# A change to a kernel

A Trainium2 kernel in Tile. Each change is traced through the code before it is run; then its result is given, and at the end why.

## The inputs

From the reference program:

~~~python
kernel_name = 'mk_prb_d1_jaxref_r4_6372e9'
_drawn_inputs = setup_inputs
def setup_inputs(seed: int=0):
    np.random.seed(seed)
    _w = jnp.asarray
    def _L0_attn_setup():
        import jax, jax.numpy as jnp
        import numpy as np
        EMBED_DIM = 256
        NUM_HEADS = 16
        HEAD_DIM = EMBED_DIM // NUM_HEADS
        NUM_FEATS = 64
        YAT_EPS = 0.1
        BATCH = 4
        SEQ = 1024
        def _spherical_features(x, projection):
            x_norm = x / (jnp.linalg.norm(x, axis=-1, keepdims=True) + 1e-08)
            proj = jnp.einsum('bhsd,hfd->bhsf', x_norm, projection)
            return jax.nn.relu(proj) + YAT_EPS
        key = jax.random.key(seed)
        ks = jax.random.split(key, 6)
        s = 1.0 / np.sqrt(EMBED_DIM)
        return {'x': jax.random.normal(ks[0], (BATCH, SEQ, EMBED_DIM), jnp.float32), 'Wq': jax.random.normal(ks[1], (EMBED_DIM, EMBED_DIM), jnp.float32) * s, 'bq': jnp.zeros((EMBED_DIM,), jnp.float32), 'Wk': jax.random.normal(ks[2], (EMBED_DIM, EMBED_DIM), jnp.float32) * s, 'bk': jnp.zeros((EMBED_DIM,), jnp.float32), 'Wv': jax.random.normal(ks[3], (EMBED_DIM, EMBED_DIM), jnp.float32) * s, 'bv': jnp.zeros((EMBED_DIM,), jnp.float32), 'Wo': jax.random.normal(ks[4], (EMBED_DIM, EMBED_DIM), jnp.float32) * s, 'bo': jnp.zeros((EMBED_DIM,), jnp.float32), 'projection': jax.random.normal(ks[5], (NUM_HEADS, NUM_FEATS, HEAD_DIM), jnp.float32)}
    _L0_attn_in = _L0_attn_setup()
    def _L0_ffn_setup():
        import jax, jax.numpy as jnp
        import numpy as np
        NUM_EXPERTS = 8
        TOP_K = 2
        CAP_RATIO = 1.25
        INIT_STD = 0.02
        key = jax.random.key(seed)
        k1, k2, k3, k4 = jax.random.split(key, 4)
        B, T, H, F = (4, 512, 256, 1024)
        x = jax.random.normal(k1, (B, T, H), jnp.float32)
        router_w = jax.random.normal(k2, (NUM_EXPERTS, H), jnp.float32) * INIT_STD
        w1 = jax.random.normal(k3, (NUM_EXPERTS, H, F), jnp.float32) * INIT_STD
        w2 = jax.random.normal(k4, (NUM_EXPERTS, F, H), jnp.float32) * INIT_STD
        return {'x': x, 'router_w': router_w, 'w1': w1, 'w2': w2}
    _L0_ffn_in = _L0_ffn_setup()
    _d = {'L0_attn_x': _L0_attn_in['x'], 'L0_attn_Wq': _L0_attn_in['Wq'], 'L0_attn_bq': _L0_attn_in['bq'], 'L0_attn_Wk': _L0_attn_in['Wk'], 'L0_attn_bk': _L0_attn_in['bk'], 'L0_attn_Wv': _L0_attn_in['Wv'], 'L0_attn_bv': _L0_attn_in['bv'], 'L0_attn_Wo': _L0_attn_in['Wo'], 'L0_attn_bo': _L0_attn_in['bo'], 'L0_attn_projection': _L0_attn_in['projection'], 'L0_ffn_router_w': _L0_ffn_in['router_w'], 'L0_ffn_w1': _L0_ffn_in['w1'], 'L0_ffn_w2': _L0_ffn_in['w2']}
    _x0 = _d['L0_attn_x']
    _d['L0_attn_x'] = jax.random.normal(jax.random.fold_in(jax.random.key(seed), 1), (8, 1024, 256), dtype=_x0.dtype)
    del _x0
    return _d
def setup_inputs(seed=0):
    import zlib
    import numpy as np
    out = dict(_drawn_inputs(seed))
    spreads = {'L0_attn_bq': (0.0, 0.8),
     'L0_attn_bk': (0.0, 0.8),
     'L0_attn_bv': (0.0, 0.1),
     'L0_attn_bo': (0.0, 0.1)}
    factors = {'L0_attn_Wq': 5.889, 'L0_attn_Wk': 5.289, 'L0_attn_Wv': 2.89, 'L0_attn_projection': 8.0}
    for name, (base, spread) in spreads.items():
        noise = np.random.default_rng([zlib.crc32(name.encode()), seed]).standard_normal(out[name].shape)
        drawn = base * np.exp(spread * noise) if base else spread * noise
        out[name] = jnp.asarray(drawn.astype(out[name].dtype))
    for name, factor in factors.items():
        out[name] = (out[name] * factor).astype(out[name].dtype)
    return out
~~~

## The kernel

This version passes the check below.

~~~python
from contextlib import ExitStack
import concourse.bass as bass
import concourse.tile as tile
from concourse.ap import dram_disjoint_views
from concourse import mybir
from concourse.masks import make_identity
from concourse._compat import with_exitstack
F32 = mybir.dt.float32
F32R = mybir.dt.float32r
BF16 = mybir.dt.bfloat16
I32 = mybir.dt.int32
AF = mybir.ActivationFunctionType
ALU = mybir.AluOpType
AX = mybir.AxisListType
P = 128
B, S, D = 8, 1024, 256
NTOK = B * S
H, HD, NF = 16, 16, 64
E, FF = 8, 1024
CAP = int(1.25 * NTOK * 2 / E) + 1
TPE = -(-CAP // P)
SLOTS = TPE * P
TPH = 4
HB = NTOK // (TPH * P)
QKV_N = 3 * D + E
RT = 8
NV1 = 10
NKP = 3
KACT = True
QDVE = False
NFC = FF // P
MBLOCKS = [(0, 4), (4, 4), (8, 4), (12, 4), (16, 4), (20, 1)]
SKEW = 2
@with_exitstack
def kernel_body(
    ctx: ExitStack,
    tc: tile.TileContext,
    x: bass.AP,
    Wq: bass.AP,
    bq: bass.AP,
    Wk: bass.AP,
    bk: bass.AP,
    Wv: bass.AP,
    bv: bass.AP,
    Wo: bass.AP,
    bo: bass.AP,
    proj: bass.AP,
    router_w: bass.AP,
    w1: bass.AP,
    w2: bass.AP,
    out: bass.AP,
):
    nc = tc.nc
    xf = x.rearrange("b s d -> (b s) d")
    dram = ctx.enter_context(tc.tile_pool(name="dram", bufs=1, space=bass.MemoryType.DRAM))
    xn_d = dram.tile([NTOK + P, D], F32, name="xn_d")
    tbl = dram.tile([E * SLOTS, 2], I32, name="tbl")
    const = ctx.enter_context(tc.tile_pool(name="const", bufs=1))
    ident = const.tile([P, P], F32, name="ident")
    make_identity(nc, ident)
    cnt_f = const.tile([P, E], F32, name="cnt_f")
    nc.vector.memset(cnt_f, 0.0)
    def split(dst_hi, dst_lo, src, neg=False, hi_eng=None):
        sc = -1.0 if neg else 1.0
        nc.scalar.mul(dst_hi, src, sc)
        if neg:
            nc.vector.scalar_tensor_tensor(
                dst_lo, src, -1.0, dst_hi.bitcast(F32), ALU.mult, ALU.subtract
            )
        else:
            nc.vector.tensor_tensor(dst_lo, src, dst_hi.bitcast(F32), ALU.subtract)
    with ExitStack() as actx:
        ac = actx.enter_context(tc.tile_pool(name="ac", bufs=1))
        pst = actx.enter_context(tc.tile_pool(name="pst", bufs=2, space=bass.MemoryType.PSUM))
        psm = actx.enter_context(tc.tile_pool(name="psm", bufs=5, space=bass.MemoryType.PSUM))
        pskv = actx.enter_context(tc.tile_pool(name="pskv", bufs=1, space=bass.MemoryType.PSUM))
        nc.scalar.preload_act_table_set("natural_log_exp_and_others")
        tblv = dram_disjoint_views(tbl, 2 * RT)
        whi = ac.tile([P, 2, QKV_N], F32R, name="whi")
        wlo = ac.tile([P, 2, QKV_N], F32R, name="wlo")
        wohi = ac.tile([P, 2, D], F32R, name="wohi")
        wolo = ac.tile([P, 2, D], F32R, name="wolo")
        bbc = ac.tile([P, 2 * D], F32, name="bbc")
        bobc = ac.tile([P, D], F32, name="bobc")
        phi = ac.tile([P, 4, D], F32R, name="phi")
        plo = ac.tile([P, 4, D], F32R, name="plo")
        c01 = ac.tile([P, 1], F32, name="c01")
        nc.vector.memset(c01, 0.1)
        ufull = ac.tile([P, P], BF16, name="ufull")
        nc.vector.memset(ufull, 1.0)
        ustr = ac.tile([P, P], BF16, name="ustr")
        nc.gpsimd.memset(ustr, 0.0)
        nc.gpsimd.affine_select(
            ustr, ustr, pattern=[[-1, P]], compare_op=ALU.is_ge, fill=1.0, base=0, channel_multiplier=1
        )
        wexp = ac.tile([P, RT, E], F32, name="wexp")
        with tc.tile_pool(name="ini", bufs=1) as ini:
            tinit = ini.tile([P, E * TPE, 2], I32, name="tinit")
            nc.gpsimd.memset(tinit, 0)
            nc.gpsimd.iota(tinit[:, :, 0], pattern=[[0, E * TPE]], base=NTOK, channel_multiplier=1)
            nc.sync.dma_start(
                tbl.rearrange("(e p t) c -> p e t c", e=E, p=P),
                tinit.rearrange("p (e t) c -> p e t c", e=E),
            )
            zrow = ini.tile([P, D], F32, name="zrow")
            nc.gpsimd.memset(zrow, 0.0)
            nc.sync.dma_start(xn_d[NTOK : NTOK + P, :], zrow)
            nc.sync.dma_start(out[NTOK : NTOK + P, :], zrow)
            wexp_i = ini.tile([P, RT, E], I32, name="wexp_i")
            nc.gpsimd.iota(wexp_i, pattern=[[0, RT], [-1, E]], base=E, channel_multiplier=0)
            nc.vector.tensor_copy(wexp, wexp_i)
            wst = ini.tile([P, 2, QKV_N], F32, name="wst")
            for i, w in enumerate((Wq, Wk, Wv)):
                nc.scalar.dma_start(wst[:, :, i * D : (i + 1) * D], w.rearrange("(k p) n -> p k n", p=P))
            wost = ini.tile([P, 2, D], F32, name="wost")
            nc.scalar.dma_start(wost, Wo.rearrange("(k p) n -> p k n", p=P))
            for i, bvec in enumerate((bq, bk)):
                nc.scalar.dma_start(bbc[:, i * D : (i + 1) * D], bvec.partition_broadcast(P))
            nc.scalar.dma_start(bobc, bo.partition_broadcast(P))
            rwt = ini.tile([E, D], F32, name="rwt")
            nc.scalar.dma_start(rwt, router_w)
            prs = ini.tile([NF, 4, 2, 64], F32, name="prs")
            for r in range(2):
                for s in range(4):
                    nc.scalar.dma_start(
                        prs[:, s, r, :].rearrange("f (i d) -> f i d", d=HD),
                        proj[4 * s : 4 * s + 4].rearrange("h f d -> f h d"),
                    )
            for k in range(2):
                pt = pst.tile([P, 512], F32, tag="tr", name="ptr")
                nc.tensor.transpose(pt[:, :E], rwt[:, k * P : (k + 1) * P], ident[:E, :E])
                nc.vector.tensor_copy(wst[:, k, 3 * D :], pt[:, :E])
            for k in range(2):
                split(whi[:, k, :], wlo[:, k, :], wst[:, k, :])
            split(wohi, wolo, wost, neg=True)
            bvc = ini.tile([P, 2], F32, name="bvc")
            nc.scalar.dma_start(bvc, bv.rearrange("(k p) -> p k", p=P), allow_slow_non_contiguous=True)
            bvf = ini.tile([P, 2, P], F32, name="bvf")
            nc.vector.tensor_copy(bvf, bvc.unsqueeze(2).to_broadcast([P, 2, P]))
            pbv = psm.tile([P, 512], F32, tag="mm", name="pbv")
            for k in range(2):
                nc.tensor.matmul(pbv[:, :D], bvf[:, k, :], wost[:, k, :], start=k == 0, stop=k == 1)
            nc.vector.tensor_tensor(bobc, bobc, pbv[:, :D], ALU.add)
            msk = ini.tile([P, 4], F32, name="msk")
            mi = ini.tile([P, 4], I32, name="mi")
            nc.gpsimd.iota(mi, pattern=[[0, 4]], base=0, channel_multiplier=1)
            mi2 = ini.tile([P, 4], I32, name="mi2")
            nc.gpsimd.iota(mi2, pattern=[[1, 4]], base=0, channel_multiplier=0)
            nc.vector.tensor_scalar(mi, mi, 63, 4, ALU.bitwise_and, ALU.logical_shift_right)
            nc.vector.tensor_tensor(msk, mi, mi2, ALU.is_equal)
            for s in range(4):
                pt = pst.tile([P, 512], F32, tag="tr", name="ptp")
                nc.tensor.transpose(pt[:, :NF], prs[:, s].rearrange("f r c -> f (r c)"), ident[:NF, :NF])
                pf = ini.tile([P, 4, NF], F32, name="pf", bufs=2)
                nc.vector.tensor_tensor(
                    pf,
                    pt[:, :NF].unsqueeze(1).to_broadcast([P, 4, NF]),
                    msk.unsqueeze(2).to_broadcast([P, 4, NF]),
                    ALU.mult,
                )
                split(
                    phi[:, s, :].rearrange("p (i f) -> p i f", f=NF),
                    plo[:, s, :].rearrange("p (i f) -> p i f", f=NF),
                    pf,
                )
        wk = actx.enter_context(tc.tile_pool(name="wk", bufs=2))
        v1s = [ac.tile([P, H, 32], F32, name=f"v1_{i}") for i in range(NV1)]
        for v1 in v1s:
            nc.gpsimd.memset(v1, 0.0)
            nc.gpsimd.memset(v1[:, :, 16:17], 1.0)
        kps = [ac.tile([P, H, NF + 1], F32, name=f"kp_{i}") for i in range(NKP)]
        for kp in kps:
            nc.gpsimd.memset(kp[:, :, NF : NF + 1], 1.0)
        nums = [ac.tile([P, 8, 32], F32, name=f"num_{i}") for i in range(2)]
        dens = [ac.tile([P, 8, 32], F32, name=f"den_{i}") for i in range(2)]
        for i in range(2):
            nc.gpsimd.memset(nums[i], 0.0)
            nc.gpsimd.memset(dens[i], 0.0)
        def rsqrt(dst, v, n, tag):
            l = wk.tile([P, n], F32, tag=tag + "l", name="rs_l")
            nc.scalar.activation(l, v, AF.Ln)
            r = wk.tile([P, n], F32, tag=tag + "r", name="rs_r")
            nc.scalar.activation(r, l, AF.Exp, scale=-0.5)
            t = wk.tile([P, n], F32, tag=tag + "t", name="rs_t")
            nc.vector.tensor_tensor(t, r, r, ALU.mult)
            nc.vector.scalar_tensor_tensor(t, t, -0.5, v, ALU.mult, ALU.mult)
            nc.vector.scalar_tensor_tensor(dst, t, 1.5, r, ALU.add, ALU.mult)
        qts = {}
        kvp = {}
        nds = {}
        lgs = {}
        qks = {}
        lns = {}
        xns = {}
        def tiles(ap, hb):
            return ap[hb * TPH * P : (hb + 1) * TPH * P, :].rearrange("(t p) d -> p t d", p=P)
        def stage_l(hb):
            xt = wk.tile([P, TPH, D], F32, tag="xt", name="xt")
            nc.sync.dma_start(xt, tiles(xf, hb))
            st = wk.tile([P, TPH, 6], F32, tag="st", name="st")
            mv = wk.tile([P, TPH, 2], F32, tag="mv", name="mv")
            for t in range(TPH):
                nc.vector.bn_stats(st[:, t, :], xt[:, t, :])
                nc.vector.bn_aggr(mv[:, t, :], st[:, t, :])
            ve = wk.tile([P, TPH], F32, tag="ve", name="ve")
            nc.vector.tensor_scalar(ve, mv[:, :, 1], 1e-5, None, ALU.add)
            rstd = wk.tile([P, TPH], F32, tag="rstd", name="rstd", bufs=6)
            rsqrt(rstd, ve, TPH, "ln")
            nmr = wk.tile([P, TPH], F32, tag="nmean", name="nmean", bufs=6)
            nc.vector.scalar_tensor_tensor(nmr, mv[:, :, 0], -1.0, rstd, ALU.mult, ALU.mult)
            lns[hb] = rstd, nmr
            xn = wk.tile([P, TPH, D], F32, tag="xn", name="xn")
            for t in range(TPH):
                nc.scalar.activation(
                    xn[:, t, :], xt[:, t, :], AF.Identity, bias=nmr[:, t : t + 1], scale=rstd[:, t : t + 1]
                )
            nc.sync.dma_start(tiles(xn_d, hb), xn)
            xns[hb] = xn
            yield 1
        def stage_a(hb):
            b, hh = divmod(hb, 2)
            xn = xns.pop(hb)
            qk = wk.tile([P, TPH, 2 * D], F32, tag="qk", name="qk", bufs=3)
            if hh == 0:
                lgs[b] = wk.tile([P, RT, E], F32, tag="lg", name="lg")
            lg = lgs[b]
            ss = wk.tile([P, TPH, 2 * H], F32, tag="ss", name="ss")
            for tp in range(TPH // 2):
                pt = pst.tile([P, 2, 2, P], F32, tag="tr", name="px")
                for k in range(2):
                    for i in range(2):
                        nc.tensor.transpose(pt[:, k, i, :], xn[:, 2 * tp + i, k * P : (k + 1) * P], ident)
                xhi = wk.tile([P, 2, 2, P], F32R, tag="xhi", name="xhi")
                xlo = wk.tile([P, 2, 2, P], F32R, tag="xlo", name="xlo")
                split(xhi, xlo, pt)
                yield 0.4
                for i in range(2):
                    t = 2 * tp + i
                    pqk = psm.tile([P, 512], F32, tag="mm", name="pqk")
                    pv = psm.tile([P, 512], F32, tag="mm", name="pv")
                    n = 0
                    for k in range(2):
                        for a, w in ((xhi, whi), (xhi, wlo), (xlo, whi)):
                            nc.tensor.matmul(pqk, a[:, k, i, :], w[:, k, 0:512], start=n == 0, stop=n == 5)
                            nc.tensor.matmul(pv[:, : D + E], a[:, k, i, :], w[:, k, 512:], start=n == 0, stop=n == 5)
                            n += 1
                        yield 1.0
                    nc.vector.tensor_tensor(qk[:, t, :], pqk, bbc, ALU.add)
                    v1 = v1s[(hb * TPH + t) % NV1]
                    nc.scalar.copy(v1[:, :, 0:HD], pv[:, :D].rearrange("p (h d) -> p h d", d=HD))
                    nc.scalar.copy(lg[:, hh * TPH + t, :], pv[:, D : D + E])
                    sq = wk.tile([P, 512], F32, tag="sq", name="sq")
                    nc.scalar.activation(sq, qk[:, t, :], AF.Square)
                    nc.vector.tensor_reduce(
                        ss[:, t, :], sq.rearrange("p (h d) -> p h d", d=HD), axis=AX.X, op=ALU.add
                    )
            sv = ss.rearrange("p t h -> p (t h)")
            nc.vector.tensor_scalar(sv, sv, 1e-30, None, ALU.max)
            rs = wk.tile([P, TPH * 2 * H], F32, tag="rs", name="rs")
            rsqrt(rs, sv, TPH * 2 * H, "nm")
            nc.vector.tensor_tensor(rs, rs, sv, ALU.mult)
            nc.vector.tensor_scalar(rs, rs, 1e-8, None, ALU.add)
            rn = wk.tile([P, TPH, 2 * H], F32, tag="rn", name="rn")
            nc.vector.reciprocal(rn.rearrange("p t h -> p (t h)"), rs)
            for t in range(TPH):
                q3 = qk[:, t, :].rearrange("p (h d) -> p h d", d=HD)
                nc.gpsimd.tensor_tensor(q3, q3, rn[:, t, :].unsqueeze(2).to_broadcast([P, 2 * H, HD]), ALU.mult)
            qks[hb] = qk
        def stage_r(b):
            lg = lgs.pop(b)
            tok0 = b * RT * P
            N3 = [P, RT, E]
            def w3(name):
                return wk.tile(N3, F32, tag="r_" + name, name="r_" + name)
            def w2t(name):
                return wk.tile([P, RT], F32, tag="r_" + name, name="r_" + name)
            def bc(a):
                return a.unsqueeze(2).to_broadcast(N3)
            def pick(l, m, name):
                nc.vector.tensor_reduce(m, l, axis=AX.X, op=ALU.max)
                s = w3("s" + name)
                nc.vector.tensor_tensor(s, l, bc(m), ALU.is_equal)
                nc.vector.tensor_tensor(s, s, wexp, ALU.mult)
                iw = w2t("iw" + name)
                nc.vector.tensor_reduce(iw, s, axis=AX.X, op=ALU.max)
                oh = w3("oh" + name)
                nc.vector.tensor_tensor(oh, s, bc(iw), ALU.is_equal)
                return iw, oh
            m1, m2 = w2t("m1"), w2t("m2")
            iw1, oh1 = pick(lg, m1, "1")
            yield 1
            l2 = w3("l2")
            nc.vector.scalar_tensor_tensor(l2, oh1, -3.0e38, lg, ALU.mult, ALU.add)
            iw2, oh2 = pick(l2, m2, "2")
            yield 1
            ex = w3("ex")
            nc.vector.tensor_tensor(ex, lg, bc(m1), ALU.subtract)
            nc.scalar.activation(ex, ex, AF.Exp)
            se = w2t("se")
            nc.vector.tensor_reduce(se, ex, axis=AX.X, op=ALU.add)
            nc.vector.reciprocal(se, se)
            nc.vector.tensor_tensor(ex, ex, bc(se), ALU.mult)
            pr = wk.tile([P, 2, RT], F32, tag="r_pr", name="r_pr")
            tmp = w3("tmp")
            for i, oh in enumerate((oh1, oh2)):
                nc.vector.tensor_tensor(tmp, ex, oh, ALU.mult)
                nc.vector.tensor_reduce(pr[:, i, :], tmp, axis=AX.X, op=ALU.add)
            dn = w2t("dn")
            nc.vector.tensor_tensor(dn, pr[:, 0, :], pr[:, 1, :], ALU.add)
            nc.vector.reciprocal(dn, dn)
            ent = wk.tile([P, RT, 2, 2], I32, tag="r_ent", name="r_ent")
            nc.gpsimd.iota(ent[:, :, :, 0], pattern=[[P, RT], [0, 2]], base=tok0, channel_multiplier=1)
            for i in range(2):
                nc.vector.tensor_tensor(ent[:, :, i, 1].bitcast(F32), pr[:, i, :], dn, ALU.mult)
            yield 1
            am = wk.tile(N3, BF16, tag="r_am", name="r_am")
            nc.vector.tensor_tensor(am, oh1, oh2, ALU.add)
            pp = pst.tile([P, 512], F32, tag="tr", name="pp")
            W = (RT + 1) * E
            nc.tensor.matmul(pp[:, : RT * E], ustr, am.rearrange("p t e -> p (t e)"), start=True, stop=False, skip_group_check=True)
            for t in range(RT):
                n = RT - t
                nc.tensor.matmul(
                    pp[:, (t + 1) * E : W].rearrange("p (n e) -> p n e", e=E),
                    ufull,
                    am[:, t : t + 1, :].to_broadcast([P, n, E]),
                    start=False,
                    stop=t == RT - 1,
                    skip_group_check=True,
                )
            yield 1
            rk = w3("rk")
            nc.vector.tensor_tensor(
                rk,
                pp[:, : RT * E].rearrange("p (t e) -> p t e", e=E),
                cnt_f.unsqueeze(1).to_broadcast(N3),
                ALU.add,
            )
            nc.vector.tensor_tensor(cnt_f, cnt_f, pp[:, RT * E : W], ALU.add)
            rr = wk.tile([P, 2, RT], F32, tag="r_rr", name="r_rr")
            for i, oh in enumerate((oh1, oh2)):
                nc.vector.tensor_tensor(tmp, rk, oh, ALU.mult)
                nc.vector.tensor_reduce(rr[:, i, :], tmp, axis=AX.X, op=ALU.add)
            yield 1
            ri = wk.tile([P, 2, RT], I32, tag="r_ri", name="r_ri")
            nc.vector.tensor_copy(ri, rr)
            lo = wk.tile([P, 2, RT], I32, tag="r_lo", name="r_lo")
            nc.vector.tensor_scalar(lo, ri, P - 1, None, ALU.bitwise_and)
            nc.vector.tensor_scalar(ri, ri, 7, None, ALU.logical_shift_right)
            ad = wk.tile([P, 2, RT], F32, tag="r_ad", name="r_ad")
            nc.vector.scalar_tensor_tensor(ad, lo, float(TPE), ri, ALU.mult, ALU.add)
            for i, iw in enumerate((iw1, iw2)):
                nc.vector.scalar_tensor_tensor(ad[:, i, :], iw, -float(SLOTS), ad[:, i, :], ALU.mult, ALU.add)
            nc.vector.tensor_scalar(rr, rr, float(CAP), 65536.0, ALU.is_ge, ALU.mult)
            adr = wk.tile([P, 2, RT], I32, tag="r_adr", name="r_adr")
            nc.vector.scalar_tensor_tensor(adr, ad, float(E * SLOTS), rr, ALU.add, ALU.add)
            yield 1
            for t in range(RT):
                for i in range(2):
                    nc.gpsimd.indirect_dma_start(
                        tblv[2 * t + i][:, :],
                        bass.IndirectOffsetOnAxis(ap=adr[:, i, t : t + 1], axis=0),
                        ent[:, t, i, :],
                        None,
                        bounds_check=E * SLOTS - 1,
                        oob_is_err=False,
                    )
                yield 0.2
        def stage_b(hb):
            b, hh = divmod(hb, 2)
            qk = qks.pop(hb)
            if hh == 0:
                kvp[b] = pskv.tile([P, 4, NF + 1], F32, tag="kv", name="kv")
            kts = []
            qts[hb] = []
            def stacks(c):
                pt = pst.tile([P, TPH, P], F32, tag="tr", name="pqkt")
                for t in range(TPH):
                    nc.tensor.transpose(pt[:, t, :], qk[:, t, c * P : (c + 1) * P], ident)
                for i in range(2):
                    if c < 2:
                        s = wk.tile([P, TPH, P], F32R, tag="qt", name="qt", bufs=12)
                        qts[hb].append(s)
                    else:
                        s = wk.tile([P, TPH, P], F32R, tag="kt", name="kt", bufs=5)
                        kts.append(s)
                    hi, lo = slice(64 * i, 64 * i + 64), slice(64 - 64 * i, 128 - 64 * i)
                    nc.scalar.copy(s[hi], pt[hi])
                    nc.vector.tensor_tensor(s[lo], pt[hi], s[hi].bitcast(F32), ALU.subtract)
            def kv(t):
                v1 = v1s[(hb * TPH + t) % NV1]
                kp = kps[(hb * TPH + t) % NKP]
                tt = hh * TPH + t
                for g in range(4):
                    for j in range(4):
                        h = 2 * (4 * (g // 2) + j) + g % 2
                        nc.tensor.matmul(
                            kvp[b][32 * j : 32 * j + 32, g, :],
                            v1[:, h, :],
                            kp[:, h, :],
                            start=tt == 0 and g == 0,
                            stop=tt == 7 and g == 3,
                            skip_group_check=True,
                        )
            stacks(2)
            yield 0.43
            stacks(3)
            yield 0.43
            for t in range(TPH):
                kp = kps[(hb * TPH + t) % NKP]
                for s2 in range(2):
                    pf = psm.tile([P, 2, D], F32, tag="mm", name="pf")
                    for i in range(2):
                        s = 2 * s2 + i
                        nc.tensor.matmul(pf[:, i, :], kts[s][:, t, :], phi[:, s, :], start=True, stop=False)
                        nc.tensor.matmul(pf[:, i, :], kts[s][:, t, :], plo[:, s, :], start=False, stop=True)
                    dst = kp[:, 8 * s2 : 8 * s2 + 8, 0:NF]
                    src = pf.rearrange("p i (h f) -> p (i h) f", f=NF)
                    if s2 == 0 or KACT:
                        nc.scalar.activation(dst, src, AF.Relu)
                    else:
                        nc.vector.tensor_scalar(dst, src, 0.0, None, ALU.max)
                    yield 0.43
                if t > 0:
                    kv(t - 1)
                    yield 1.03
                if t in (0, 2):
                    stacks(t // 2)
                    yield 0.43
            kv(TPH - 1)
            if hh == 1:
                nds[b] = kv_done(b)
            yield 1.03
        def kv_done(b):
            num, den = nums[b % 2], dens[b % 2]
            kvc = wk.tile([P, 4], F32, tag="kvc", name="kvc")
            nc.vector.tensor_scalar(kvc, kvp[b][:, :, NF], 0.1, None, ALU.mult)
            kvs = wk.tile([P, 4, NF], F32, tag="kvs", name="kvs")
            nc.vector.tensor_tensor(kvs, kvp[b][:, :, 0:NF], kvc.unsqueeze(2).to_broadcast([P, 4, NF]), ALU.add)
            pt = pst.tile([P, 2, 4, 32], F32, tag="tr", name="ptk")
            for g in range(2):
                nc.tensor.transpose(
                    pt[:, g].rearrange("p j m -> p (j m)"),
                    kvs[:, 2 * g : 2 * g + 2, :].rearrange("p g f -> p (g f)"),
                    ident,
                )
            for gg in range(2):
                r = slice(64 * gg, 64 * gg + 64)
                c = slice(16 * gg, 16 * gg + 16)
                for g in range(2):
                    nc.vector.tensor_copy(num[r, 4 * g : 4 * g + 4, c], pt[r, g, :, 0:16])
                    nc.vector.tensor_copy(
                        den[r, 4 * g : 4 * g + 4, c], pt[r, g, :, 16:17].to_broadcast([64, 4, 16])
                    )
            pc = pst.tile([P, 512], F32, tag="tr", name="pc")
            for p in range(8):
                j, c = p % 4, p // 4
                for i, m in enumerate((num, den)):
                    nc.tensor.matmul(
                        pc[32 * j : 32 * j + 32, 2 * c + i : 2 * c + i + 1], m[:, p, :], c01, start=True, stop=True
                    )
            cb = wk.tile([P, 4], F32, tag="cb", name="cb")
            nc.vector.tensor_copy(cb, pc[:, :4])
            return num, den, cb
        def stage_c(hb):
            b, hh = divmod(hb, 2)
            num, den, cb = nds[b]
            xt = wk.tile([P, TPH, D], F32, tag="xs", name="xs")
            nc.sync.dma_start(xt, tiles(xf, hb))
            rstd, nmr = lns.pop(hb)
            sc = wk.tile([P, TPH], F32, tag="sc", name="sc")
            nc.gpsimd.tensor_scalar(sc, rstd, 1.0, None, ALU.add)
            for t in range(TPH):
                nc.scalar.activation(
                    xt[:, t, :], xt[:, t, :], AF.Identity, bias=nmr[:, t : t + 1], scale=sc[:, t : t + 1]
                )
            nc.gpsimd.tensor_tensor(xt, xt, bobc.unsqueeze(1).to_broadcast([P, TPH, D]), ALU.add)
            ohi = wk.tile([P, 2, 512], F32R, tag="ohi", name="ohi", bufs=1)
            olo = wk.tile([P, 2, 512], F32R, tag="olo", name="olo", bufs=1)
            for c in range(2):
                qps = []
                for j in range(4):
                    p = 4 * c + j
                    pf = psm.tile([P, 512], F32, tag="mm", name="pfq")
                    s, q = divmod(p, 2)
                    rhs = qts[hb][s].rearrange("p t n -> p (t n)")
                    nc.tensor.matmul(pf, phi[:, s, q * P : (q + 1) * P], rhs, start=True, stop=False)
                    nc.tensor.matmul(pf, plo[:, s, q * P : (q + 1) * P], rhs, start=False, stop=True)
                    qp = wk.tile([P, 512], F32, tag="qp", name="qp", bufs=6)
                    if j == 3 and QDVE:
                        nc.vector.tensor_scalar(qp, pf, 0.0, None, ALU.max)
                    else:
                        nc.scalar.activation(qp, pf, AF.Relu)
                    qps.append(qp)
                    yield 0.43
                pn = psm.tile([P, 512], F32, tag="mm", name="pn")
                pd = psm.tile([P, 512], F32, tag="mm", name="pd")
                for pso, m in ((pd, den), (pn, num)):
                    for j in range(4):
                        nc.tensor.matmul(
                            pso[32 * j : 32 * j + 32, :], m[:, 4 * c + j, :], qps[j], start=True, stop=True
                        )
                    yield 1.02
                dbias = cb[:, 2 * c + 1 : 2 * c + 2]
                rd = wk.tile([P, 512], F32, tag="rd", name="rd")
                nc.scalar.activation(rd, pd, AF.Ln, bias=dbias)
                nc.scalar.activation(rd, rd, AF.Exp, scale=-1.0)
                dd = wk.tile([P, 512], F32, tag="dd", name="dd")
                nc.vector.scalar_tensor_tensor(dd, pd, dbias, rd, ALU.add, ALU.mult)
                nc.vector.scalar_tensor_tensor(dd, dd, -2.0, rd, ALU.add, ALU.mult)
                nc.vector.scalar_tensor_tensor(dd, pn, cb[:, 2 * c : 2 * c + 1], dd, ALU.add, ALU.mult)
                split(ohi[:, c, :], olo[:, c, :], dd)
            qts.pop(hb)
            for tp in range(2):
                po = psm.tile([P, 2, D], F32, tag="mm", name="po")
                for i in range(2):
                    t = 2 * tp + i
                    n = 0
                    for c in range(2):
                        for a, w in ((ohi, wohi), (ohi, wolo), (olo, wohi)):
                            nc.tensor.matmul(
                                po[:, i, :], a[:, c, t * P : (t + 1) * P], w[:, c, :], start=n == 0, stop=n == 5
                            )
                            n += 1
                ot = wk.tile([P, 2, D], F32, tag="ot", name="ot")
                nc.vector.tensor_tensor(ot, po, xt[:, 2 * tp : 2 * tp + 2, :], ALU.add)
                r0 = (hb * TPH + 2 * tp) * P
                nc.sync.dma_start(out[r0 : r0 + 2 * P, :].rearrange("(t p) d -> p t d", p=P), ot)
                yield 1.3
        COST = {"l": 1, "r": 7.7, "a": 8.8, "b": 9.4, "c": 10.1}
        def interleave(gens):
            live = [[0.0, COST[k], g] for k, g in gens]
            while live:
                live.sort(key=lambda z: z[0] / z[1])
                z = live[0]
                try:
                    z[0] += next(z[2]) + 1e-3
                except StopIteration:
                    live.pop(0)
        for i in range(-3, HB + 2):
            gens = []
            if i + 3 < HB:
                gens.append(("l", stage_l(i + 3)))
            if 0 <= i - 2:
                gens.append(("c", stage_c(i - 2)))
            if 0 <= i < HB:
                gens.append(("b", stage_b(i)))
            if 0 <= i + 2 < HB:
                gens.append(("a", stage_a(i + 2)))
            if 0 <= i and i % 2 == 0 and i < HB:
                gens.append(("r", stage_r(i // 2)))
            interleave(gens)
    moe(ctx, tc, ident, xn_d, tbl, cnt_f, w1, w2, out, split)
def moe(ctx, tc, ident, xn_d, tbl, cnt_f, w1, w2, out, split):
    nc = tc.nc
    mw = ctx.enter_context(tc.tile_pool(name="mw", bufs=2))
    mk = ctx.enter_context(tc.tile_pool(name="mk", bufs=2))
    ps1 = ctx.enter_context(tc.tile_pool(name="ps1", bufs=2, space=bass.MemoryType.PSUM))
    pstr = ctx.enter_context(tc.tile_pool(name="pstr", bufs=2, space=bass.MemoryType.PSUM))
    ps2 = ctx.enter_context(tc.tile_pool(name="ps2", bufs=4, space=bass.MemoryType.PSUM))
    cnt_i = mk.tile([P, E + 1], I32, name="cnt_i", bufs=1)
    cmax = mk.tile([P, 1], F32, name="cmax", bufs=1)
    nc.vector.tensor_copy(cnt_i[:, :E], cnt_f)
    nc.vector.tensor_reduce(cmax, cnt_f, axis=AX.X, op=ALU.max)
    nc.vector.tensor_copy(cnt_i[:, E : E + 1], cmax)
    def load_weights(e):
        w1h = mw.tile([P, 2, FF], F32R, tag="w1h", name="w1h")
        w1l = mw.tile([P, 2, FF], F32R, tag="w1l", name="w1l")
        w2h = mw.tile([P, NFC, D], F32R, tag="w2h", name="w2h")
        w2l = mw.tile([P, NFC, D], F32R, tag="w2l", name="w2l")
        sl = mk.tile([P, TPE, 2], I32, tag="sl", name="sl", bufs=3)
        nc.sync.dma_start(sl, tbl[e * SLOTS : (e + 1) * SLOTS, :].rearrange("(p t) c -> p t c", p=P))
        def part(i):
            k, j = i % 4 // 2, i % 2
            st = mw.tile([P, 512], F32, tag="wst", name="wst", bufs=3)
            if i < 4:
                c = slice(512 * j, 512 * j + 512)
                nc.sync.dma_start(st, w1[e, k * P : (k + 1) * P, c])
                split(w1h[:, k, c], w1l[:, k, c], st)
            else:
                q = 2 * (2 * k + j)
                s3 = st.rearrange("p (c n) -> p c n", n=D)
                nc.sync.dma_start(s3, w2[e, q * P : (q + 2) * P, :].rearrange("(c p) n -> p c n", p=P))
                split(w2h[:, q : q + 2, :], w2l[:, q : q + 2, :], s3)
        return (w1h, w1l, w2h, w2l, sl), part
    def gather(sl, t0, nt):
        xg = mk.tile([P, 4, D], F32, tag="xg", name="xg", bufs=3)
        for t in range(nt):
            nc.gpsimd.indirect_dma_start(
                xg[:, t, :], None, xn_d[:, :], bass.IndirectOffsetOnAxis(ap=sl[:, t0 + t, 0:1], axis=0)
            )
        return xg
    def to_rows(xg, nt):
        N = nt * P
        xh = mk.tile([P, 2, 512], F32R, tag="xh", name="xh")
        xl = mk.tile([P, 2, 512], F32R, tag="xl", name="xl")
        for k in range(2):
            pt = pstr.tile([P, 512], F32, tag="tr", name="pt")
            for t in range(nt):
                nc.tensor.transpose(pt[:, t * P : (t + 1) * P], xg[:, t, k * P : (k + 1) * P], ident)
            split(xh[:, k, :N], xl[:, k, :N], pt[:, :N])
        return xh, xl
    def layer1(wts, x2, N, f):
        w1h, w1l = wts[0], wts[1]
        xh, xl = x2
        ph = ps1.tile([P, 512], F32, tag="h", name="ph")
        n = 0
        for k in range(2):
            for w, a in ((w1h, xh), (w1l, xh), (w1h, xl)):
                nc.tensor.matmul(ph[:, :N], w[:, k, f * P : (f + 1) * P], a[:, k, :N], start=n == 0, stop=n == 5)
                n += 1
        return ph
    def act(ph, N):
        h = mk.tile([P, 512], F32, tag="h", name="h", bufs=3)
        nc.scalar.activation(h[:, :N], ph[:, :N], AF.Silu)
        hh = mk.tile([P, 512], F32R, tag="hh", name="hh", bufs=4)
        hl = mk.tile([P, 512], F32R, tag="hl", name="hl", bufs=4)
        nc.vector.tensor_copy(hh[:, :N], h[:, :N])
        nc.vector.tensor_tensor(hl[:, :N], h[:, :N], hh[:, :N].bitcast(F32), ALU.subtract)
        return hh, hl
    def layer2(wts, py, h2, nt, f):
        w2h, w2l = wts[2], wts[3]
        hh, hl = h2
        for t in range(nt):
            c = slice(t * P, (t + 1) * P)
            o = py[t // 2][:, t % 2, :]
            first = f == 0 and t % 2 == 0
            last = f == NFC - 1 and (t % 2 == 1 or t == nt - 1)
            nc.tensor.matmul(o, hh[:, c], w2h[:, f, :], start=first, stop=False, skip_group_check=True)
            nc.tensor.matmul(o, hh[:, c], w2l[:, f, :], start=False, stop=False, skip_group_check=True)
            nc.tensor.matmul(o, hl[:, c], w2h[:, f, :], start=False, stop=last, skip_group_check=True)
    def combine(sl, py, t0, nt):
        yo = mk.tile([P, 4, D], F32, tag="yo", name="yo")
        for t in range(nt):
            nc.vector.tensor_scalar(
                yo[:, t, :], py[t // 2][:, t % 2, :], sl[:, t0 + t, 1:2].bitcast(F32), None, ALU.mult
            )
        for t in range(nt):
            nc.gpsimd.indirect_dma_start(
                out[:, :],
                bass.IndirectOffsetOnAxis(ap=sl[:, t0 + t, 0:1], axis=0),
                yo[:, t, :],
                None,
                compute_op=ALU.add,
            )
    def new_py(nt):
        return [ps2.tile([P, 2, D], F32, tag="y", name="py") for i in range((nt + 1) // 2)]
    wts, part = load_weights(0)
    for i in range(8):
        part(i)
    blocks = [(e, t0, nt) for e in range(E) for t0, nt in MBLOCKS]
    W = {0: wts}
    parts = {}
    XG = {}
    X = {}
    def prefetch(n):
        if n < len(blocks):
            e, t0, nt = blocks[n]
            XG[n] = gather(W[e][4], t0, nt)
    prefetch(0)
    prefetch(1)
    X[0] = to_rows(XG.pop(0), blocks[0][2])
    hs, pys = {}, {}
    def finish(v):
        n, f = divmod(v, NFC)
        e, t0, nt = blocks[n]
        if f == 0:
            pys[n] = new_py(nt)
        layer2(W[e], pys[n], hs.pop(v), nt, f)
        if f == NFC - 1:
            combine(W[e][4], pys.pop(n), t0, nt)
    for n, (e, t0, nt) in enumerate(blocks):
        if t0 == 0 and e + 1 < E:
            W[e + 1], part = load_weights(e + 1)
            todo = [(part, i) for i in range(8)]
        for f in range(NFC):
            u = n * NFC + f
            if f == 1:
                prefetch(n + 2)
            if f == 4 and n + 1 < len(blocks):
                X[n + 1] = to_rows(XG.pop(n + 1), blocks[n + 1][2])
            if f % 2 == 0 and todo:
                p, i = todo.pop(0)
                p(i)
            hs[u] = act(layer1(W[e], X[n], nt * P, f), nt * P)
            if u >= SKEW:
                finish(u - SKEW)
        X.pop(n)
    for v in range(len(blocks) * NFC - SKEW, len(blocks) * NFC):
        finish(v)
_INS = [
    "L0_attn_x",
    "L0_attn_Wq",
    "L0_attn_bq",
    "L0_attn_Wk",
    "L0_attn_bk",
    "L0_attn_Wv",
    "L0_attn_bv",
    "L0_attn_Wo",
    "L0_attn_bo",
    "L0_attn_projection",
    "L0_ffn_router_w",
    "L0_ffn_w1",
    "L0_ffn_w2",
]
_OUTS = [((NTOK + P, D), "float32")]
def kernel(**inputs):
    import numpy as _np
    import concourse.bacc as _bacc
    import concourse.tile as _tile
    from concourse import mybir as _mybir
    from concourse.bass_utils import run_bass_kernel_spmd as _run
    nc = _bacc.Bacc("TRN2", target_bir_lowering=False, num_devices=1)
    arrays, args = {}, []
    for name in _INS:
        a = _np.ascontiguousarray(inputs[name])
        arrays[f"in_{name}_dram"] = a
        args.append(nc.dram_tensor(f"in_{name}_dram", a.shape, _mybir.dt.from_np(a.dtype), kind="ExternalInput").ap())
    for i, (shape, dtype) in enumerate(_OUTS):
        dt = _mybir.dt.from_np(_np.dtype(dtype))
        args.append(nc.dram_tensor(f"out_{i}_dram", shape, dt, kind="ExternalOutput").ap())
    with _tile.TileContext(nc) as tc:
        kernel_body(tc, *args)
    r = _run(nc, [arrays], core_ids=[0])
    return r.results[0]["out_0_dram"][:NTOK].reshape(B, S, D)
~~~

## The check

Each version is built for the chip and then run in the instruction-level simulator with its race detector on. The run must end, and the outputs must be finite and agree with the reference within bounds. A version can fail by a data race, a semaphore race, a deadlock, NaN or inf, wrong values, a read of memory that it has not written, or a refusal by the build. The simulator fills memory that was never written with NaN and refuses most reads of bytes that still belong to an earlier tile. Tile gives a tile its slot at its first write; tiles of one tag take their slots in the order in which the code first writes them, while other ready work may be reordered; a deadlock over slots is found when the kernel is built.

## Change 1, to the kernel above

~~~diff
--- before.py
+++ after.py
@@ -3,6 +3,7 @@
 import concourse.tile as tile
 from concourse.ap import dram_disjoint_views
 from concourse import mybir
+from concourse.engine_type import EngineType
 from concourse.masks import make_identity
 from concourse._compat import with_exitstack
 F32 = mybir.dt.float32
@@ -29,7 +30,8 @@
 KACT = True
 QDVE = False
 NFC = FF // P
-MBLOCKS = [(0, 4), (4, 4), (8, 4), (12, 4), (16, 4), (20, 1)]
+T1 = 16
+OB = 1
 SKEW = 2
 @with_exitstack
 def kernel_body(
@@ -555,14 +557,16 @@
     nc = tc.nc
     mw = ctx.enter_context(tc.tile_pool(name="mw", bufs=2))
     mk = ctx.enter_context(tc.tile_pool(name="mk", bufs=2))
-    ps1 = ctx.enter_context(tc.tile_pool(name="ps1", bufs=2, space=bass.MemoryType.PSUM))
-    pstr = ctx.enter_context(tc.tile_pool(name="pstr", bufs=2, space=bass.MemoryType.PSUM))
+    ps1 = ctx.enter_context(tc.tile_pool(name="ps1", bufs=3, space=bass.MemoryType.PSUM))
+    pstr = ctx.enter_context(tc.tile_pool(name="pstr", bufs=1, space=bass.MemoryType.PSUM))
     ps2 = ctx.enter_context(tc.tile_pool(name="ps2", bufs=4, space=bass.MemoryType.PSUM))
-    cnt_i = mk.tile([P, E + 1], I32, name="cnt_i", bufs=1)
-    cmax = mk.tile([P, 1], F32, name="cmax", bufs=1)
-    nc.vector.tensor_copy(cnt_i[:, :E], cnt_f)
-    nc.vector.tensor_reduce(cmax, cnt_f, axis=AX.X, op=ALU.max)
-    nc.vector.tensor_copy(cnt_i[:, E : E + 1], cmax)
+    cnt_i = mk.tile([1, 2 * E + 1], I32, name="cnt_i", bufs=1)
+    over = mk.tile([1, 3, E], F32, name="over", bufs=1)
+    for i, lim in enumerate((T1 * P, (T1 + 1) * P)):
+        nc.vector.tensor_scalar(over[:, i, :], cnt_f[0:1, :], float(lim), None, ALU.is_gt)
+    nc.vector.tensor_tensor(over[:, 1, :], over[:, 0, :], over[:, 1, :], ALU.add)
+    nc.vector.tensor_reduce(over[:, 2, 0:1], cnt_f[0:1, :], axis=AX.X, op=ALU.max)
+    nc.vector.tensor_copy(cnt_i, over.rearrange("p a e -> p (a e)")[:, : 2 * E + 1])
     def load_weights(e):
         w1h = mw.tile([P, 2, FF], F32R, tag="w1h", name="w1h")
         w1l = mw.tile([P, 2, FF], F32R, tag="w1l", name="w1l")
@@ -590,16 +594,17 @@
                 xg[:, t, :], None, xn_d[:, :], bass.IndirectOffsetOnAxis(ap=sl[:, t0 + t, 0:1], axis=0)
             )
         return xg
-    def to_rows(xg, nt):
+    def to_rows(xg, nt, k, x2=None):
         N = nt * P
-        xh = mk.tile([P, 2, 512], F32R, tag="xh", name="xh")
-        xl = mk.tile([P, 2, 512], F32R, tag="xl", name="xl")
-        for k in range(2):
-            pt = pstr.tile([P, 512], F32, tag="tr", name="pt")
-            for t in range(nt):
-                nc.tensor.transpose(pt[:, t * P : (t + 1) * P], xg[:, t, k * P : (k + 1) * P], ident)
-            split(xh[:, k, :N], xl[:, k, :N], pt[:, :N])
-        return xh, xl
+        if x2 is None:
+            xh = mk.tile([P, 2, 512], F32R, tag="xh", name="xh")
+            xl = mk.tile([P, 2, 512], F32R, tag="xl", name="xl")
+            x2 = xh, xl
+        pt = pstr.tile([P, 512], F32, tag="tr", name="pt")
+        for t in range(nt):
+            nc.tensor.transpose(pt[:, t * P : (t + 1) * P], xg[:, t, k * P : (k + 1) * P], ident)
+        split(x2[0][:, k, :N], x2[1][:, k, :N], pt[:, :N])
+        return x2
     def layer1(wts, x2, N, f):
         w1h, w1l = wts[0], wts[1]
         xh, xl = x2
@@ -610,11 +615,11 @@
                 nc.tensor.matmul(ph[:, :N], w[:, k, f * P : (f + 1) * P], a[:, k, :N], start=n == 0, stop=n == 5)
                 n += 1
         return ph
-    def act(ph, N):
+    def act(ph, N, tag="", bufs=4):
         h = mk.tile([P, 512], F32, tag="h", name="h", bufs=3)
         nc.scalar.activation(h[:, :N], ph[:, :N], AF.Silu)
-        hh = mk.tile([P, 512], F32R, tag="hh", name="hh", bufs=4)
-        hl = mk.tile([P, 512], F32R, tag="hl", name="hl", bufs=4)
+        hh = mk.tile([P, 512], F32R, tag="hh" + tag, name="hh", bufs=bufs)
+        hl = mk.tile([P, 512], F32R, tag="hl" + tag, name="hl", bufs=bufs)
         nc.vector.tensor_copy(hh[:, :N], h[:, :N])
         nc.vector.tensor_tensor(hl[:, :N], h[:, :N], hh[:, :N].bitcast(F32), ALU.subtract)
         return hh, hl
@@ -645,49 +650,138 @@
             )
     def new_py(nt):
         return [ps2.tile([P, 2, D], F32, tag="y", name="py") for i in range((nt + 1) // 2)]
-    wts, part = load_weights(0)
-    for i in range(8):
-        part(i)
-    blocks = [(e, t0, nt) for e in range(E) for t0, nt in MBLOCKS]
-    W = {0: wts}
-    parts = {}
-    XG = {}
-    X = {}
+    def weights_now(e):
+        w, part = load_weights(e)
+        for i in range(8):
+            part(i)
+        return w
+    def over_rows(e):
+        xg = gather(W[e][4], T1, 2)
+        pt = pstr.tile([P, 2, 2 * P], F32, tag="tr", name="pto")
+        for k in range(2):
+            for t in range(2):
+                nc.tensor.transpose(pt[:, k, t * P : (t + 1) * P], xg[:, t, k * P : (k + 1) * P], ident)
+        xh = mk.tile([P, 2, 2 * P], F32R, tag="xoh", name="xoh", bufs=1)
+        xl = mk.tile([P, 2, 2 * P], F32R, tag="xol", name="xol", bufs=1)
+        split(xh, xl, pt)
+        return xh, xl
+    def over1(e, x2, i):
+        xh, xl = x2
+        w1h, w1l = W[e][0], W[e][1]
+        phs = [ps1.tile([P, 2, 2 * P], F32, tag="h", name="pho") for _ in range(OB)]
+        for arm in tc.Switch({EngineType.PE: any_over[e]}, n=2):
+            if arm == 0:
+                for ph in phs:
+                    nc.tensor.matmul(ph.rearrange("p j n -> p (j n)"), zb[:, :P], zb, start=True, stop=True)
+            else:
+                for b in range(OB):
+                    for j in range(2):
+                        f = 2 * (OB * i + b) + j
+                        n = 0
+                        for k in range(2):
+                            for w, a in ((w1h, xh), (w1l, xh), (w1h, xl)):
+                                nc.tensor.matmul(
+                                    phs[b][:, j, :],
+                                    w[:, k, f * P : (f + 1) * P],
+                                    a[:, k, :],
+                                    start=n == 0,
+                                    stop=n == 5,
+                                )
+                                n += 1
+        return [act(ph.rearrange("p j n -> p (j n)"), 512, "o", 4) for ph in phs]
+    def over2(e, h2s):
+        w2h, w2l = W[e][2], W[e][3]
+        py = ps2.tile([P, 2, D], F32, tag="y", name="pyo")
+        for arm in tc.Switch({EngineType.PE: n_over[e]}, n=3):
+            if arm < 2:
+                nc.tensor.matmul(
+                    py.rearrange("p t d -> p (t d)"), zb[:, :P], zb, start=True, stop=arm == 0, skip_group_check=True
+                )
+            for f in range(NFC if arm else 0):
+                hh, hl = h2s[f // 2]
+                for t in range(arm):
+                    c = slice((f % 2 * 2 + t) * P, (f % 2 * 2 + t + 1) * P)
+                    for n, (a, w) in enumerate(((hh, w2h), (hh, w2l), (hl, w2h))):
+                        nc.tensor.matmul(
+                            py[:, t, :],
+                            a[:, c],
+                            w[:, f, :],
+                            start=arm == 2 and f == 0 and t == 0 and n == 0,
+                            stop=f == NFC - 1 and t == arm - 1 and n == 2,
+                            skip_group_check=True,
+                        )
+        combine(W[e][4], [py], T1, 2)
+    zb = mk.tile([P, 512], BF16, name="zb", bufs=1)
+    nc.vector.memset(zb, 0.0)
+    any_over, n_over = [], []
+    for e in range(E):
+        any_over.append(nc.tensor.value_load(cnt_i[0:1, e : e + 1], min_val=0, max_val=1))
+        n_over.append(nc.tensor.value_load(cnt_i[0:1, E + e : E + e + 1], min_val=0, max_val=2))
+    W = {0: weights_now(0)}
+    blocks = [(e, t0) for e in range(E) for t0 in range(0, T1, 4)]
+    XG, X = {}, {}
     def prefetch(n):
         if n < len(blocks):
-            e, t0, nt = blocks[n]
-            XG[n] = gather(W[e][4], t0, nt)
+            e, t0 = blocks[n]
+            XG[n] = gather(W[e][4], t0, 4)
     prefetch(0)
     prefetch(1)
-    X[0] = to_rows(XG.pop(0), blocks[0][2])
+    X[0] = to_rows(XG[0], 4, 0)
+    to_rows(XG[0], 4, 1, X[0])
     hs, pys = {}, {}
     def finish(v):
         n, f = divmod(v, NFC)
-        e, t0, nt = blocks[n]
+        e, t0 = blocks[n]
         if f == 0:
-            pys[n] = new_py(nt)
-        layer2(W[e], pys[n], hs.pop(v), nt, f)
+            pys[n] = new_py(4)
+        layer2(W[e], pys[n], hs.pop(v), 4, f)
         if f == NFC - 1:
-            combine(W[e][4], pys.pop(n), t0, nt)
-    for n, (e, t0, nt) in enumerate(blocks):
-        if t0 == 0 and e + 1 < E:
+            combine(W[e][4], pys.pop(n), t0, 4)
+    ho, xo = {}, {}
+    for n, (e, t0) in enumerate(blocks):
+        first, last = t0 == 0, t0 == T1 - 4
+        if first and e + 1 < E:
             W[e + 1], part = load_weights(e + 1)
             todo = [(part, i) for i in range(8)]
         for f in range(NFC):
             u = n * NFC + f
             if f == 1:
                 prefetch(n + 2)
-            if f == 4 and n + 1 < len(blocks):
-                X[n + 1] = to_rows(XG.pop(n + 1), blocks[n + 1][2])
+            if last and f == 2:
+                xo[e] = over_rows(e)
+            if n + 1 < len(blocks):
+                if f == 3:
+                    X[n + 1] = to_rows(XG[n + 1], 4, 0)
+                if f == 5:
+                    to_rows(XG[n + 1], 4, 1, X[n + 1])
             if f % 2 == 0 and todo:
                 p, i = todo.pop(0)
                 p(i)
-            hs[u] = act(layer1(W[e], X[n], nt * P, f), nt * P)
+            hs[u] = act(layer1(W[e], X[n], 4 * P, f), 4 * P)
             if u >= SKEW:
                 finish(u - SKEW)
-        X.pop(n)
-    for v in range(len(blocks) * NFC - SKEW, len(blocks) * NFC):
+            if first and e > 0 and f < 4 // OB:
+                ho.setdefault(e - 1, []).extend(over1(e - 1, xo[e - 1], f))
+            if first and e > 0 and f == 4 // OB + 1:
+                over2(e - 1, ho.pop(e - 1))
+    n = len(blocks) * NFC
+    for v in range(n - SKEW, n):
         finish(v)
+    for i in range(4 // OB):
+        ho.setdefault(E - 1, []).extend(over1(E - 1, xo[E - 1], i))
+    over2(E - 1, ho.pop(E - 1))
+    most = nc.values_load(cnt_i[0:1, 2 * E : 2 * E + 1], min_val=0, max_val=NTOK)
+    with tc.If(most > (T1 + 2) * P):
+        nt = TPE - T1 - 2
+        for e in range(E):
+            w = weights_now(e)
+            xg = gather(w[4], T1 + 2, nt)
+            x2 = to_rows(xg, nt, 0)
+            to_rows(xg, nt, 1, x2)
+            py = new_py(nt)
+            for f in range(NFC):
+                layer2(w, py, act(layer1(w, x2, nt * P, f), nt * P), nt, f)
+            combine(w[4], py, T1 + 2, nt)
 _INS = [
     "L0_attn_x",
     "L0_attn_Wq",
~~~

### Trace

**Step 1, hunks.**
- Imports `EngineType`. `MBLOCKS` becomes `T1 = 16`, `OB = 1`.
- PSUM: ps1 goes from 2 to 3 buffers, pstr from 2 to 1, ps2 stays at 4.
- `cnt_i` becomes [1, 17] and `over` is a new [1, 3, 8]; both sit in mk.
- `to_rows` does one k per call. `act` gains a tag suffix and bufs.
- New `weights_now`, `over_rows`, `over1`, `over2`; new tags xoh, xol, hho, hlo and a tile zb.
- 16 `value_load` on the tensor engine, PE switches, four blocks per expert instead of six, overflow work deferred into the next expert's first block, and a final `tc.If` for tiles 18 to 20.

**Step 2, coverage of slots.** CAP = 2560 + 1 = 2561, TPE = 21, SLOTS = 2688. Main blocks take t0 = 0, 4, 8, 12, which is tiles 0..15. `over2` takes 16 and 17. The `If` takes `nt = TPE - T1 - 2` = 3 tiles, 18..20. The table address is lo·21 + (rank >> 7), so tile t holds ranks 128t..128t+127, and count > 2048 is exactly "tile 16 holds a token". All 21 tiles are covered.

**Step 3, the counts.** `over[:, 0, :]` is cnt > 2048 and `over[:, 1, :]` is cnt > 2176; their sum is 0, 1 or 2. `over[:, 2, 0:1]` is the maximum. The copy takes flat elements 0..16: rows 0 and 1 (16 values) plus element 16, which is `over[:, 2, 0]`. Elements 17..23 are never written, but `[:, : 2 * E + 1]` excludes them. `cnt_f` holds the same total on every partition because `ufull` is all ones, so row 0 suffices. The loads index e and 8+e, within bounds 1 and 2, and the maximum is at 16.

**Step 4, space.** PSUM: 3 + 1 + 4 = 8 banks, each tile 2 KiB (`pho` is 2·256·4 bytes, `pto` the same). It fits exactly. SBUF growth is zb 1 KiB, xoh and xol 4 KiB, hho and hlo 16 KiB, on roughly 130 KiB; the attention pools have closed by then. No limit is near.

**Step 5, over1.** Does every bank get written before `act` reads it? Arm 0 writes all 512 columns with `zb`, memset earlier; bf16 [128,128] against [128,512] is legal and one bank wide. Silu of 0 is 0. Arm 1: for i = 0, f = 0, 1; for i = 3, f = 6, 7. Six matmuls per j run with start on n = 0. The j = 1 `start` clears the whole bank's bits, but j = 0 has already stopped and its data stays; the Trainium skill's PSUM page says only bits are cleared. Correct.

**Step 6, over2.** Activation column (f%2·2 + t)·128 matches the layout j·256 + t·128, and `h2s[f // 2]` holds the pair.
- Arm 0: zeros everywhere, stopped.
- Arm 1: the zero matmul starts the bank and sets all 512 columns' bits; then t = 0 accumulates onto zero, start being false because `arm == 2` fails. The t = 1 half remains zero, and `combine` reads finite data.
- Arm 2: no zero matmul. start at f = 0, t = 0, n = 0 clears the bank; the first t = 1 matmul finds clear bits and overwrites, and later ones add. This is the skill's rule of one `first_mm` per bank with disjoint columns.

Could arm 0 drop a token? n_over = 0 means count ≤ 2048, so tiles 16 and 17 are padding with weight 0 and rows NTOK+p. The p values are distinct within one scatter, so the accumulate sees no repeated index.

**Step 7, weights against deferred work.** w1h has two slots. In the first block of e, f = 0, `p(i)` runs part 0 and writes w1h[e+1], needing the slot of w1h[e-1]. But `over1(e - 1, xo[e - 1], f)` reads w1h[e-1] at f = 0..3, later in the code. Is this a cycle? The blocked split needs over1(e-1, 3) finished. That needs ps1 slots, freed by Silu on the scalar engine for earlier tiles, plus xoh and xol from the previous block. None of those needs w1h[e+1], whose first reader is block 0 of e+1. The staging tag wst fills with parts 0..2 and part 3 waits, but only weight loads use it. Since other ready work may be scheduled ahead of a first write that lacks a slot, there is no cycle, only delay. It would become one only if a Switch forbade moving earlier-coded work past it; the described rule is that the block's contents are one unit, which does not say that.

w2h: part 4 comes in block 1, f = 0, while `over2(e-1)` stands at block 0, f = 5. That order is straightforward. sl has 3 slots; sl[e-2]'s last read, in over2(e-2), precedes load_weights(e+1).

**Step 8, other tags.** xg, 3 slots, in a last block n: n+1 and n+2 are held and the overflow gather at f = 2 takes the third; n itself was transposed at f = 3 and 5 of block n-1. The following prefetch, at f = 1 of n+1, needs a free slot, and n+1's last read is at f = 5 of n. The y tag: pys[n] takes two at f = 2, pyo a third at f = 5, and pys[n+1] the free one plus one released when pyo or pys[n] is combined; no holder waits on a later one. xoh with one slot: xo[e-1] is last read at f = 3 of the first block of e, three blocks before xo[e] is written.

**Step 9, main loop ends.** Block 0: u = 0, 1 finish nothing; u = 2 finishes v = 0. Middle, n = 4, u = 33 finishes v = 31 and combines expert 0's block 3 through W[0], still live. Last: `n = 32·8`, finishing 254 and 255, then the four over1 calls and over2 for expert 7. For expert 7 `todo` is the emptied list, so the name exists. X[n+1] has both k halves written at f = 3 and f = 5 before layer1 of n+1.

**Step 10, the If.** N = 384, two py tiles; py[1][:, 1] is neither written nor read. `last` for t = 2 is met by `t == nt - 1`. Weights, sl, gather and combine are all inside the branch. If it is skipped, no expert exceeds 2304, so nothing is lost.

**Step 11, builder surface.** Sixteen tensor-engine values stay live, and Switch has arms with different instruction counts. How many registers the engine has, and how the arms' semaphore counts are balanced, is not printed; the Trainium skill does not say. No printed line contradicts either use.

**Step 12, weighing.** Arithmetic, indices, banks and slots all close. The riskiest new access is the read of w1h[e-1] in `over1` after w1h[e+1] is written in code order; it is closed by the absence of any dependence of `over1` on that write, with slots given only at first write. The residual risk is a build-time deadlock there, or a register shortage. The forecast is a pass.

Verdict before the run: it passes the check (chance of passing: 69 in 100).

### Result

The version passed the check.

## Why change 1 passed

A near version read memory that it had not written, or went out of bounds:

~~~text
RuntimeError: Attempt to read data for psum tensor pho_9588 (id: 668) accessed memory that's potentially conflicting with
  - ph_9503 (line 611, id: 665)
~~~

From that version to this one:

~~~diff
--- before.py
+++ after.py
@@ -671,5 +671,8 @@
         phs = [ps1.tile([P, 2, 2 * P], F32, tag="h", name="pho") for _ in range(OB)]
         for arm in tc.Switch({EngineType.PE: any_over[e]}, n=2):
-            if arm == 1:
+            if arm == 0:
+                for ph in phs:
+                    nc.tensor.matmul(ph.rearrange("p j n -> p (j n)"), zb[:, :P], zb, start=True, stop=True)
+            else:
                 for b in range(OB):
                     for j in range(2):
@@ -691,4 +694,8 @@
         py = ps2.tile([P, 2, D], F32, tag="y", name="pyo")
         for arm in tc.Switch({EngineType.PE: n_over[e]}, n=3):
+            if arm < 2:
+                nc.tensor.matmul(
+                    py.rearrange("p t d -> p (t d)"), zb[:, :P], zb, start=True, stop=arm == 0, skip_group_check=True
+                )
             for f in range(NFC if arm else 0):
                 hh, hl = h2s[f // 2]
@@ -700,9 +707,11 @@
                             a[:, c],
                             w[:, f, :],
-                            start=f == 0 and t == 0 and n == 0,
+                            start=arm == 2 and f == 0 and t == 0 and n == 0,
                             stop=f == NFC - 1 and t == arm - 1 and n == 2,
                             skip_group_check=True,
                         )
         combine(W[e][4], [py], T1, 2)
+    zb = mk.tile([P, 512], BF16, name="zb", bufs=1)
+    nc.vector.memset(zb, 0.0)
     any_over, n_over = [], []
     for e in range(E):
~~~

The weakest place is `over1`: the PE matmuls sit inside a `tc.Switch`, while `act(ph.rearrange("p j n -> p (j n)"), 512, "o", 4)` runs unconditionally after it. If `any_over[e]` is 0, arm 1 is skipped, so arm 0 must fill the bank. `nc.tensor.matmul(ph.rearrange("p j n -> p (j n)"), zb[:, :P], zb, start=True, stop=True)` writes all 512 columns, and `nc.vector.memset(zb, 0.0)` makes them zero.

The near version had only `if arm == 1:`. Its message names a read of `pho_9588` over bytes still belonging to `ph_9503`. Both carry tag `"h"` in `ps1`, so with arm 0 taken (16384 picks over 8 experts average 2048, so at least one expert is not over and takes it; arm 1 writes all 512 columns) `pho` received a slot but no write, and the Silu read the earlier tile's bytes. The message names both tiles; the rule that such a read is refused is the check's.

`over2` has the same shape: `combine(W[e][4], [py], T1, 2)` always reads both halves, and the `arm < 2` matmul fills what the arms leave empty. With `start=arm == 2 and ...`, arm 1 then adds onto that zero, as the Trainium skill's PSUM page describes for a matmul without `first_mm` where the bit is set. That `pyo` would have failed next was not run. The pass settles nothing about the chip.

The trace in hindsight. The forecast was right. Step 5 decided it by asking "Does every bank get written before `act` reads it?" and finding arm 0's full-width matmul; step 6 did the same for the three arms of `over2`. 

Step 12 ranked the w1h read as riskiest, while the near version broke at the `pho` read closed in step 5. Step 7 relied on the scheduler moving work past a Switch, and step 11 on an unprinted register count and branch handling. The pass settles both doubts for this build: no slot deadlock and no refusal.

To carry over. When matmuls move into a runtime Switch and their PSUM tile is read unconditionally afterwards, check for each arm, the empty one included, that every column read is written in that arm or in the same tile ahead of the Switch.
